# Prologue schedule: which first-pass slots carry the later batches' g products, and where the scalar engine takes the first row of maxima among its copies

A Trainium2 kernel in raw Bass, reviewed for correctness before it was run.

## The reference

~~~python
import numpy as np
import jax
import jax.numpy as jnp
def _softmax(x, axis=-1):
    return jax.nn.softmax(x, axis=axis)
def _gelu(x):
    return jax.nn.gelu(x, approximate=True)
def _silu(x):
    return jax.nn.silu(x)
def _sigmoid(x):
    return jax.nn.sigmoid(x)
def _layernorm(x, axis=-1, eps=1e-05):
    m = jnp.mean(x, axis=axis, keepdims=True)
    v = jnp.var(x, axis=axis, keepdims=True)
    return (x - m) / jnp.sqrt(v + eps)
def _scatter_add(tgt, idx, src, axis=0):
    return tgt.at[idx].add(src)
def _segment_sum(src, seg, n):
    return jax.ops.segment_sum(src, seg, n)
kernel_name = 'mk_xattn_ffn_d1_seqx_r8_7a9b1c'
def setup_inputs(seed: int=0):
    np.random.seed(seed)
    _w = jnp.asarray
    def _rec_inputs():
        import jax
        import jax.numpy as jnp
        _rk = jax.random.key(seed)
        x = -0.0002928 + 1 * jax.random.normal(jax.random.fold_in(_rk, 1), (8, 56, 128), jnp.float32)
        _lenS = 56 - jax.random.randint(jax.random.fold_in(_rk, 7), (8,), 0, max(1, 56 // 4) + 1, jnp.int32)
        _lenS2 = 1500 - jax.random.randint(jax.random.fold_in(_rk, 8), (8,), 0, max(1, 1500 // 4) + 1, jnp.int32)
        _ctx_768P = jax.random.normal(jax.random.fold_in(_rk, 11), (8, 16, 96), jnp.float32)
        _ctx_768c = jax.random.dirichlet(jax.random.fold_in(_rk, 511), 0.3 * jnp.ones((16,), jnp.float32), (8, 1500))
        _ctx_768t = jnp.einsum('bsk,bkd->bsd', _ctx_768c, _ctx_768P)
        _ctx_768t = _ctx_768t * jax.lax.rsqrt(jnp.mean(jnp.square(_ctx_768t)) + 1e-12) * 0.953939
        ctx_768 = 2.09791e-05 + 1.00001 * (_ctx_768t + 0.3 * jax.random.normal(jax.random.fold_in(_rk, 611), (8, 1500, 96), jnp.float32))
        return (x, ctx_768)
    x, ctx_768 = _rec_inputs()
    def _L0_xattn_setup():
        import jax, jax.numpy as jnp
        import numpy as np
        N_HEADS = 16
        D_HEAD = 64
        key = jax.random.key(seed)
        ks = jax.random.split(key, 7)
        B, SQ, SKV = (2, 256, 256)
        D_MODEL, D_COND, D_ATTN = (128, 96, N_HEADS * D_HEAD)
        return {'x': jax.random.normal(ks[0], (B, SQ, D_MODEL), jnp.float32), 'cond': jax.random.normal(ks[1], (B, SKV, D_COND), jnp.float32), 'w_q': jax.random.normal(ks[2], (D_MODEL, D_ATTN), jnp.float32) * D_MODEL ** (-0.5), 'w_k': jax.random.normal(ks[3], (D_COND, D_ATTN), jnp.float32) * D_COND ** (-0.5), 'w_v': jax.random.normal(ks[4], (D_COND, D_ATTN), jnp.float32) * D_COND ** (-0.5), 'w_out': jax.random.normal(ks[5], (D_ATTN, D_MODEL), jnp.float32) * D_ATTN ** (-0.5), 'b_out': jnp.zeros((D_MODEL,), jnp.float32)}
    _L0_xattn_all = _L0_xattn_setup()
    _L0_xattn_in = {k: v for k, v in _L0_xattn_all.items() if k in ('w_q', 'w_k', 'w_v', 'w_out', 'b_out')}
    del _L0_xattn_all
    def _L0_ffn_setup():
        import jax, jax.numpy as jnp
        import numpy as np
        INT8_MAX = 127.0
        def _absmax_scale(x, axes):
            amax = jnp.max(jnp.abs(x), axis=axes, keepdims=True)
            return jnp.maximum(amax, 1e-12) / INT8_MAX
        key = jax.random.key(seed)
        k1, k2 = jax.random.split(key)
        lhs = jax.random.normal(k1, (4, 1024, 128), dtype=jnp.float32)
        rhs = jax.random.normal(k2, (128, 128), dtype=jnp.float32)
        return {'lhs': lhs, 'rhs': rhs}
    _L0_ffn_all = _L0_ffn_setup()
    _L0_ffn_in = {k: v for k, v in _L0_ffn_all.items() if k in ('rhs',)}
    del _L0_ffn_all
    return {'x': x, 'ctx_768': ctx_768, 'L0_xattn_w_q': _L0_xattn_in['w_q'], 'L0_xattn_w_k': _L0_xattn_in['w_k'], 'L0_xattn_w_v': _L0_xattn_in['w_v'], 'L0_xattn_w_out': _L0_xattn_in['w_out'], 'L0_xattn_b_out': _L0_xattn_in['b_out'], 'L0_ffn_rhs': _L0_ffn_in['rhs']}
def reference(x, ctx_768, L0_xattn_w_q, L0_xattn_w_k, L0_xattn_w_v, L0_xattn_w_out, L0_xattn_b_out, L0_ffn_rhs):
    import jax
    import jax.numpy as jnp
    def _L0_xattn_ref(x, cond, w_q, w_k, w_v, w_out, b_out):
        import jax, jax.numpy as jnp
        import numpy as np
        N_HEADS = 16
        D_HEAD = 64
        B, SQ, _ = x.shape
        SKV = cond.shape[1]
        scale = D_HEAD ** (-0.5)
        q = (x @ w_q).reshape(B, SQ, N_HEADS, D_HEAD)
        k = (cond @ w_k).reshape(B, SKV, N_HEADS, D_HEAD)
        v = (cond @ w_v).reshape(B, SKV, N_HEADS, D_HEAD)
        attn = jnp.einsum('bqhd,bkhd->bhqk', q, k) * scale
        attn = jax.nn.softmax(attn, axis=-1)
        out = jnp.einsum('bhqk,bkhd->bqhd', attn, v).reshape(B, SQ, N_HEADS * D_HEAD)
        return out @ w_out + b_out
    def _L0_ffn_ref(lhs, rhs):
        import jax, jax.numpy as jnp
        import numpy as np
        INT8_MAX = 127.0
        def _absmax_scale(x, axes):
            amax = jnp.max(jnp.abs(x), axis=axes, keepdims=True)
            return jnp.maximum(amax, 1e-12) / INT8_MAX
        lhs_scale = _absmax_scale(lhs, (2,))
        rhs_scale = _absmax_scale(rhs, (0,))
        q_lhs = jnp.clip(jnp.round(lhs / lhs_scale), -INT8_MAX, INT8_MAX).astype(jnp.int8)
        q_rhs = jnp.clip(jnp.round(rhs / rhs_scale), -INT8_MAX, INT8_MAX).astype(jnp.int8)
        acc = jax.lax.dot_general(q_lhs, q_rhs, (((2,), (0,)), ((), ())), preferred_element_type=jnp.int32)
        return acc.astype(jnp.float32) * lhs_scale * rhs_scale
    x = x + _L0_xattn_ref(_layernorm(x, axis=-1), ctx_768, L0_xattn_w_q, L0_xattn_w_k, L0_xattn_w_v, L0_xattn_w_out, L0_xattn_b_out)
    x = x + _L0_ffn_ref(_layernorm(x, axis=-1), L0_ffn_rhs)
    return x
_drawn_inputs = setup_inputs
def setup_inputs(seed=0):
    import zlib
    import numpy as np
    out = dict(_drawn_inputs(seed))
    spreads = {'L0_xattn_b_out': (0.0, 0.1)}
    factors = {}
    for name, (base, spread) in spreads.items():
        noise = np.random.default_rng([zlib.crc32(name.encode()), seed]).standard_normal(out[name].shape)
        drawn = base * np.exp(spread * noise) if base else spread * noise
        out[name] = jnp.asarray(drawn.astype(out[name].dtype))
    for name, factor in factors.items():
        out[name] = (out[name] * factor).astype(out[name].dtype)
    return out
~~~

## The kernel before

This version passed the check below.

Parts that the change does not touch are left out, as marked.

~~~python
from contextlib import ExitStack
import concourse.bass as bass
from concourse import mybir
F32 = mybir.dt.float32
F16 = mybir.dt.float16
BF16 = mybir.dt.bfloat16
ALU = mybir.AluOpType
ACT = mybir.ActivationFunctionType
AX = mybir.AxisListType
B, Q, D = 8, 56, 128
KV, DC = 1500, 96
H, DH = 16, 64
KP = 125
NT = KV // KP
ROWS = H * Q
HALF = ROWS // 2
NR = ROWS // 128
NC = 3
TC = NT // NC
CW = KV // NC
CN = 2 * DC + 1
PAIR = 2 * Q
NP = B // 2
REST = (B - 2) * Q
HG = H // 2
LAG = 2
NPB = 4
G_UP = 16.0
G_DOWN = DH ** -0.5 / G_UP
EPS = 1e-5
QMAX = 127.0
ROUND = 1.5 * 2.0 ** 23
TAIL_WARM = {("ut", 0): 10, ("ut", 1): 3, ("ft", 0): 16}
WARM_UP = 10
NFFN = 10
TILES = [(j, h) for j in range(NT) for h in (0, 1)]
LO_DVE = [(j, 0) for j in range(NT) if j not in (0, 2, 7, 10)]
LO_DVE_LAST = [(j, h) for j, h in TILES if h == 0 or j % 2 == 1]
CT = [(0, 0, "ct", 0), (0, 1, "ct", 1), (1, 0, "ct", 2)]
G = [(1, 1, "g", 0), (2, 0, "g", 1)]
WEIGHTS = [(2, 1, "wv", 0), (2, 2, "wv", 1), (4, 1, "m", 0), (5, 0, "m", 1), (11, 0, "m", 2), (11, 2, "m", 3)]
UT = [(4, 0, "ut", 0), (4, 1, "ut", 1)]
RHS = [(4, 0, "rhs", 0), (6, 0, "rhs", 1)]
OUT = [(5, 0, "out", 0), (5, 2, "out", 1), (11, 0, "ft", 0), (11, 2, "fm", 0)]
MAX_AT = [(3, 0), (3, 1), (3, 2), (4, 2), (5, 1), (5, 2), (6, 0), (6, 1), (6, 2), (7, 0), (7, 1),
          (7, 2), (8, 0), (8, 1), (8, 2), (9, 0), (9, 1), (9, 2), (10, 0), (10, 1), (10, 2)]
MAXES = [(j, a, "max", m) for m, (j, a) in enumerate(MAX_AT)]
MROW = [(8, 2, "mrow", 0), (11, 1, "mrow", 1)]
MROW_AFTER = [3 * NC + 2, NR * NC - 1]
EIGHT_HEADS = [slice(0, 8, 2), slice(1, 8, 2), slice(8, H, 2), slice(9, H, 2)]
G_BANKS = [-1, 2, 3, 1]
GREST_AT = [m for m in range(NR * NC) if m not in (7, 13, 16, 18, 20)]
GREST_BANKS = [1, 2, 3]
POOL_REST_LATER = 6
def in_order(*lists):
    return [(what, m, j, a) for j, a, _, what, m in
            sorted((j, a, n, what, m) for n, l in enumerate(lists) for j, a, what, m in l)]
def prepare():
    yield from (("ct", 0), ("ct", 1), ("ct", 2), ("g", 0), ("g", 1))
    for m in range(NR * NC):
        yield "max", m
        if m == MROW_AFTER[0] + 2:
            yield "mrow", 0
    yield "mrow", 1
PREP = [(what, m, 0, 0) for what, m in prepare()]
FIRST = in_order(RHS, CT, G, WEIGHTS, MAXES, MROW)
ODD = in_order(UT, CT, MAXES, MROW)
EVEN = in_order(OUT, UT, CT, MAXES, MROW)
LAST = in_order(UT)
TAIL = [("ut", 0, 0, 0), ("ut", 1, 0, 0), ("out", 0, 0, 0), ("out", 1, 0, 0), ("ft", 0, 0, 0), ("fm", 0, 0, 0)]
assert all(len(s) % 2 == 0 for s in (PREP, FIRST, ODD, EVEN, LAST, TAIL))
def uses(schedule, bank):
    return (len(schedule) + 1 - bank) // 2
class Step:
    def __init__(self, t0, schedule, i=None):
        self.t0, self.i, self.schedule = t0, i, schedule
        self.odd = t0 % 2
    def times(self, per, more=0):
        fixed = per * self.t0 + more
        return fixed if self.i is None else self.i * (2 * per) + fixed
    def pairs(self, per, more=0):
        fixed = per * ((self.t0 - 1) // 2) + more
        return fixed if self.i is None else self.i * per + fixed
    def freed(self, k):
        bank = k % 2
        fixed = uses(PREP, bank) + k // 2
        if self.t0 > 0:
            fixed += uses(FIRST, bank)
        if self.i is not None:
            if not self.odd:
                fixed += uses(ODD, bank)
            return self.i * (uses(ODD, bank) + uses(EVEN, bank)) + fixed
        if self.t0 > 0:
            fixed += 3 * (uses(ODD, bank) + uses(EVEN, bank))
        if self.t0 > B - 1:
            fixed += uses(LAST, bank)
        return fixed
class Prologue(Step):
    def __init__(self):
        super().__init__(-1, PREP)
        self.odd = 1
    def freed(self, k):
        return k // 2
def rows_of(s, dt, start, width):
    first = s.times(ROWS, dt * ROWS + start)
    return slice(first, first + width) if s.i is None else bass.ds(first, width)
def low_parts(batch):
    by_dve = LO_DVE_LAST if batch == B - 1 else LO_DVE
    return by_dve, [jh for jh in TILES if jh not in by_dve]
def at_least(eng, sem, value):
    if not isinstance(value, int) or value > 0:
        eng.wait_ge(sem, value)
def run_steps(eng, step):
    step(Step(0, FIRST))
    with eng.Fori(0, (B - 2) // 2) as i:
        step(Step(1, ODD, i))
        step(Step(2, EVEN, i))
    step(Step(B - 1, LAST))
def use_of(schedule, what, m):
    return [k for k, use in enumerate(schedule) if use[:2] == (what, m)][0]
def at(schedule, j, place):
    return [(k, what, m) for k, (what, m, jj, a) in enumerate(schedule) if (jj, a) == (j, place)]
def build(nc, x, ctx_kv, w_q, w_k, w_v, w_out, b_out, rhs, out):
    with ExitStack() as stack:
        def sb(name, shape, dt):
            return stack.enter_context(nc.sbuf_tensor(name, shape, dt))
        def psum(name, shape, dt):
            return stack.enter_context(nc.psum_tensor(name, shape, dt))
        def sem(name):
            return stack.enter_context(nc.semaphore(name))
        scores = psum("scores", [128, 2, 512], F32)
        side = psum("side", [128, 2, 512], F32)
        pc = psum("pc", [128, 4, 512], F32)
        ident = sb("ident", [128, 128], F32)
        ident16 = sb("ident16", [128, 128], F16)
        ones = sb("ones", [128, PAIR], F32)
        minus_half = sb("minus_half", [128, NP], F32)
        wq = sb("wq", [D, H * DH], F32)
        wk = sb("wk", [DC, H * DH], F32)
        wv = sb("wv", [DC, H * DH], F32)
        wo = sb("wo", [128, H // 2, D], F32)
        wqT = sb("wqT", [128, H // 2, D], F32)
        wkT = sb("wkT", [128, H // 2, DC], F32)
        wvT = sb("wvT", [128, H, DC], F32)
        G_hi = sb("G_hi", [D, H, DC], F16)
        G_lo = sb("G_lo", [D, H, DC], F16)
        M = sb("M", [DC, H, D], F32)
        bias = sb("bias", [PAIR, D], F32)
        rhs_in = sb("rhs_in", [D, D], F32)
        rhsT_q = sb("rhsT_q", [D, D], F32)
        rhsT_i = sb("rhsT_i", [D, D], F16)
        rhs_i = sb("rhs_i", [D, D], F16)
        rhs_sc = sb("rhs_sc", [D, 4], F32)
        rhs_diag = sb("rhs_diag", [D, D], F32)
        rhs_row = sb("rhs_row", [PAIR, D], F32)
        x_in = sb("x_in", [PAIR, NP, D], F32)
        xn = sb("xn", [PAIR, NP, D], F32)
        xb = sb("xb", [PAIR, NP, D], F32)
        xnT_hi = sb("xnT_hi", [D, B * Q], F16)
        xnT_lo = sb("xnT_lo", [D, B * Q], F16)
        st1 = sb("st1", [PAIR, NP, 6], F32)
        mv1 = sb("mv1", [PAIR, NP, 2], F32)
        ve1 = sb("ve1", [PAIR, NP], F32)
        rstd1 = sb("rstd1", [PAIR, NP], F32)
        g_hi = sb("g_hi", [DC, B * ROWS], F16)
        g_lo = sb("g_lo", [DC + 1, B * ROWS], F16)
        g32 = sb("g32", [DC, H, REST], F32)
        c32 = sb("c32", [KP, 2, NT, DC], F32)
        cn = sb("cn", [KP, 2, NT, CN + 1], F16)
        cT_hi = sb("cT_hi", [DC + 1, 2, KV], F16)
        cT_lo = sb("cT_lo", [DC, 2, KV], F16)
        maxes = sb("maxes", [128, NR, NC], F32)
        neg_max = sb("neg_max", [128, NR], F16)
        prob = sb("prob", [KP, NPB, ROWS], F32)
        prob_lo = sb("prob_lo", [KP, NPB, ROWS], F16)
        rsum = sb("rsum", [128, NR], F32)
        u_part = sb("u_part", [128, NR, CN], F32)
        u = sb("u", [128, NR, DC], F32)
        uT = sb("uT", [DC, H, 2, Q], F32)
        x1_part = sb("x1_part", [PAIR, D], F32)
        x1 = sb("x1", [PAIR, D], F32)
        st2 = sb("st2", [PAIR, 6], F32)
        mv2 = sb("mv2", [PAIR, 2], F32)
        ve2 = sb("ve2", [PAIR, 1], F32)
        rstd2 = sb("rstd2", [PAIR, 1], F32)
        xn2 = sb("xn2", [PAIR, D], F32)
        row_sc = sb("row_sc", [PAIR, 3], F32)
        q_a = sb("q_a", [PAIR, D], F32)
        q_b = sb("q_b", [PAIR, D], F32)
        q_i = sb("q_i", [PAIR, D], F16)
        q_iT = sb("q_iT", [D, PAIR], F16)
        y_a = sb("y_a", [PAIR, D], F32)
# ... lines 193 to 232 left out
        y_done = sem("y_done")
        def g_rest(g, head):
            return g.rearrange("c (b r) -> c b r", r=ROWS)[:, 2:B, head * Q:(head + 1) * Q]
        def add_parts(eng, s, n):
            if n < 0:
                return
            eng.wait_ge(u_part_done, s.times(2, -1 + n))
            at_least(eng, ut_full, s.times(2, -2))
            rows = slice(0, 4) if n == 0 else slice(4, NR)
            eng.tensor_tensor(u[:, rows, :], u_part[:, rows, 0:DC], u_part[:, rows, DC + 1:CN],
                              ALU.add).then_inc(u_done, 1)
# ... lines 244 to 248 left out
        def _(sp):
# ... lines 250 to 255 left out
            for b in range(2, B):
                sp.wait_ge(ct_full, NC * (b - 1))
                sp.wait_ge(c_lo_done, b - 1)
                sp.dma_start(c32[:, b % 2], c_dram[b]).then_inc(c_loaded[b % 2], 16)
# ... lines 260 to 268 left out
        def _(pe):
# ... lines 270 to 272 left out
            def transpose_c(s, k, c):
                n2 = (s.t0 + 1) % 2
                if c == 0:
                    at_least(pe, c_loaded[n2], s.times(8, 24 if not n2 else 16))
                bank = side_bank(s, k)
                for jj in range(TC):
# ... lines 279 to 281 left out
            def make_g(s, k, half):
                bank = side_bank(s, k)
                cols = slice((s.t0 + 1) * Q, (s.t0 + 2) * Q)
                for h in range(HG):
                    part, head = bank[0:DC, h * Q:(h + 1) * Q], half * HG + h
                    pe.matmul(part, G_hi[:, head, :], xnT_hi[:, cols], start=True, stop=False)
                    pe.matmul(part, G_hi[:, head, :], xnT_lo[:, cols], start=False, stop=False)
                    mm = pe.matmul(part, G_lo[:, head, :], xnT_hi[:, cols], start=False, stop=True)
                mm.then_inc(g_full, 1)
            def make_g_rest(head):
                if head >= len(GREST_BANKS):
                    pe.wait_ge(grest_copied, head - len(GREST_BANKS) + 1)
                part, cols = pc[0:DC, GREST_BANKS[head % 3], 0:REST], slice(B * Q - REST, B * Q)
                pe.matmul(part, G_hi[:, head, :], xnT_hi[:, cols], start=True, stop=False)
                pe.matmul(part, G_hi[:, head, :], xnT_lo[:, cols], start=False, stop=False)
                pe.matmul(part, G_lo[:, head, :], xnT_hi[:, cols], start=False, stop=True)\
                    .then_inc(grest_full, 1)
            def turn_wv(s, k, half):
# ... lines 300 to 314 left out
            def first_pass(s, k, m):
                n2 = (s.t0 + 1) % 2
                r, c = m // NC, m % NC
                if m == 0:
                    pe.wait_ge(ct_hi_done, s.times(NC, 2 * NC))
                    if s.t0 < 1:
                        pe.wait_ge(g_hi_done, s.times(2, 3))
                    else:
                        pe.wait_ge(grest_copied, H)
                if m == 3 * NC and s.t0 < 1:
                    pe.wait_ge(g_hi_done, s.times(2, 4))
                bank = side_bank(s, k)
                pe.matmul(bank[:, 0:CW], g_hi[:, rows_of(s, 1, r * 128, 128)],
                          cT_hi[0:DC, n2, c * CW:(c + 1) * CW], start=True, stop=True).then_inc(max_full, 1)
            def turn_max(s, k, m):
                bank = side_bank(s, k)
                pe.wait_ge(neg_max_done, s.times(2, 3 + m))
                for r in range(4 * m, min(4 * m + 4, NR)):
                    mm = pe.matmul(bank[DC:DC + 1, (r % 4) * 128:(r % 4 + 1) * 128], neg_max[:, r:r + 1],
                                   ident16[:, :], start=True, stop=True)
                mm.then_inc(mrow_full, 1)
            def turn_u(s, k, m):
                bank = side_bank(s, k)
                pe.wait_ge(u_done, s.times(2, -1 + m))
                for r in range(4 * m, min(4 * m + 4, NR)):
                    mm = pe.transpose(bank[0:DC, (r % 4) * 128:(r % 4 + 1) * 128], u[:, r, :], ident[:, :])
                mm.then_inc(ut_full, 1)
# ... lines 342 to 370 left out
            WORK = {"ct": transpose_c, "g": make_g, "wv": turn_wv, "m": make_m, "max": first_pass, "mrow": turn_max, "ut": turn_u,
# ... lines 372 to 393 left out
            def p_times_c(s, j, t0_off=0):
# ... lines 395 to 402 left out
                if j == 0:
                    pe.wait_ge(c_lo_done, s.times(1, 1 + t0_off))
                    at_least(pe, u_part_done, s.times(2, 2 * t0_off))
                for r in range(NR):
                    rows = slice(r * 128, (r + 1) * 128)
                    acc = pc[:, r % 4, (r // 4) * CN:(r // 4 + 1) * CN]
# ... lines 409 to 460 left out
            for k in (0, 1):
                transpose_c(pro, k, k)
            pe.wait_ge(w_act, 2)
            pe.wait_ge(w_dve, 2)
            for h in range(H):
                product_g(h)
                if h == HG - 1:
                    transpose_c(pro, 2, 2)
            pe.wait_ge(xnT_lo_done, 1)
            pe.wait_ge(G_lo_done, 2)
            make_g(pro, 3, 0)
            for p in range(1, NP):
                mm = turn_x(p)
            mm.then_inc(xnT_full, 1)
            pe.wait_ge(G_lo_done, 4)
            make_g(pro, 4, 1)
            pe.wait_ge(ident16_ready, 1)
            for k, (what, m, _, _) in enumerate(PREP[5:], 5):
                WORK[what](pro, k, m)
                if what == "max" and m in GREST_AT:
                    if m == 0:
                        pe.wait_ge(xnT_lo_done, 2)
                    make_g_rest(GREST_AT.index(m))
                elif what == "max":
                    keep_clock_up(1 if m < NR * NC - 1 else 3)
            pe.wait_ge(late_const, 3)
            run_steps(pe, step)
            s = Step(B, TAIL)
            for j in range(NT - LAG, NT):
                p_times_c(s, j, -1)
            for k, (what, m, _, _) in enumerate(TAIL):
                if (what, m) in TAIL_WARM:
                    keep_clock_up(TAIL_WARM[what, m])
                WORK[what](s, k, m)
        @block.scalar
        def _(act):
            act.dma_start(wq[:, :], w_q).then_inc(wq_loaded, 16)
            act.dma_start(x_in[:, 1:NP], x_dram[:, 1:NP]).then_inc(x_rest_loaded, 16)
            act.dma_start(wo[:, :, :], w_out.rearrange("(b p) n -> p b n", p=128)).then_inc(wo_loaded, 16)
            act.dma_start(bias[:, :], b_out.rearrange("(a n) -> a n", a=1).to_broadcast([PAIR, D]))\
                .then_inc(bias_loaded, 16)
            def ct_hi(s, k, c):
                act.wait_ge(ct_full, s.times(NC, NC + c + 1))
                act.activation(cT_hi[0:DC, (s.t0 + 1) % 2, c * CW:(c + 1) * CW], side[0:DC, k % 2, 0:CW],
                               ACT.Copy).then_inc(ct_hi_done, 1)
            def g_hi_half(s, k, half):
                act.wait_ge(g_full, s.times(2, 2 + half + 1))
                act.activation(g_hi[:, rows_of(s, 1, half * HALF, HALF)],
                               side[0:DC, k % 2, 0:HALF], ACT.Copy, scale=G_DOWN).then_inc(g_hi_done, 1)
            def g_rest_out(head):
                act.wait_ge(grest_full, head + 1)
                source = pc[0:DC, GREST_BANKS[head % 3], 0:REST]
                act.activation(g_rest(g_hi[:, :], head), source.rearrange("c (b q) -> c b q", q=Q), ACT.Copy,
                               scale=G_DOWN)
                act.activation(g32[:, head, :], source, ACT.Copy, scale=G_DOWN).then_inc(grest_copied, 1)
            def wv_out(s, k, half):
                act.wait_ge(wvT_zeroed, 1)
                act.wait_ge(wv_full, half + 1)
                for odd in (0, 1):
                    part = slice(DH * odd, DH * odd + DH)
                    mm = act.activation(wvT[part, 8 * half + odd:8 * half + 8:2, :],
                                        side[part, k % 2, 0:4 * DC].rearrange("p (a c) -> p a c", a=4), ACT.Copy)
                mm.then_inc(side_free[k % 2], 1)
            def m_out(s, k, n):
                act.wait_ge(m_full, n + 1)
                act.activation(M[:, 4 * n:4 * n + 4, :],
                               side[0:DC, k % 2, 0:4 * D].rearrange("p (h c) -> p h c", h=4), ACT.Copy)\
                    .then_inc(side_free[k % 2], 1)
            def max_row(s, k, m):
                if m == 0:
                    act.wait_ge(mrow_full, s.times(2, 2 + m + 1))
                    act.activation(g_lo[DC:DC + 1, rows_of(s, 1, 0, 512)], side[DC:DC + 1, k % 2, 0:512],
                                   ACT.Copy).then_inc(side_free[k % 2], 1)
            def u_turned(s, k, m):
                act.wait_ge(ut_full, s.times(2, -2 + m + 1))
                e2, split = (s.t0 - 1) % 2, 512 // Q
                rest = 512 % Q
                if m == 0:
                    act.activation(uT[:, split, e2, 0:rest], side[0:DC, k % 2, split * Q:512], ACT.Copy)
                    heads, whole = slice(0, split), side[0:DC, k % 2, 0:split * Q]
                else:
                    act.activation(uT[:, split, e2, rest:Q], side[0:DC, k % 2, 0:Q - rest], ACT.Copy)
                    heads, whole = slice(split + 1, H), side[0:DC, k % 2, Q - rest:ROWS - 512]
                act.activation(uT[:, heads, e2, :], whole.rearrange("c (h q) -> c h q", q=Q),
                               ACT.Copy).then_inc(side_free[k % 2], 1)
            def rhs_out(s, k, m):
                if m == 1:
                    act.wait_ge(rhs_full, 2)
                    act.activation(rhs_i[:, :], side[:, k % 2, 0:D // 2].bitcast(F16), ACT.Copy)
                    act.activation(rhs_row[:, :], side[0:PAIR, k % 2, D:2 * D], ACT.Copy)\
                        .then_inc(side_free[k % 2], 1)
            WORK = {"ct": ct_hi, "g": g_hi_half, "wv": wv_out, "m": m_out, "mrow": max_row, "ut": u_turned, "rhs": rhs_out}
            def side_work(s, j, place):
                for k, what, m in at(s.schedule, j, place):
                    if what in WORK:
                        WORK[what](s, k, m)
            def exp_half(s, j, half):
                act.wait_ge(scores_full, s.times(2 * NT, 2 * j + half + 1))
                at_least(act, pc_done, s.times(NT, j - NPB + 1))
                act.activation(prob[:, j % NPB, half * HALF:(half + 1) * HALF], scores[0:KP, half, 0:HALF],
                               ACT.Exp).then_inc(exp_done, 1)
            def split_c(s):
                n2 = (s.t0 + 1) % 2
                at_least(act, c_loaded[n2], s.times(8, 24 if not n2 else 16))
                at_least(act, pc_done, s.times(NT))
                act.activation(cn[:, n2, :, 0:DC], c32[:, n2], ACT.Copy).then_inc(c_hi_done, 1)
            def step(s):
                for j in range(NT):
                    side_work(s, j, 0)
                    exp_half(s, j, 0)
                    side_work(s, j, 1)
                    exp_half(s, j, 1)
                    side_work(s, j, 2)
                    if j == 2 and s.t0 < B - 1:
                        split_c(s)
            def copy_weights(full, to, bank, rows):
                act.wait_ge(w_full, full)
                act.activation(to.rearrange("p a c -> p (a c)"), bank[:, 0:4 * rows], ACT.Copy).then_inc(w_act, 1)
            def copy_g(full, heads, bank):
                act.wait_ge(w_full, full)
                act.activation(G_hi[:, heads, :], bank[:, 0:4 * DC].rearrange("p (h c) -> p h c", h=4),
                               ACT.Copy, scale=G_UP).then_inc(G_hi_done, 1)
            def copy_xnT(full, bank, cols):
                act.wait_ge(xnT_full, full)
                act.activation(xnT_hi[:, cols], bank[:, cols], ACT.Copy).then_inc(xnT_hi_done, 1)
            pro = Prologue()
            copy_weights(1, wqT[:, 0:4, :], pc[:, 0], D)
            copy_weights(3, wkT[:, 0:4, :], pc[:, 2], DC)
            copy_xnT(1, scores[:, 0], slice(0, PAIR))
            ct_hi(pro, 0, 0)
            ct_hi(pro, 1, 1)
            for n, bank in enumerate(G_BANKS):
                copy_g(5 + n, EIGHT_HEADS[n], (scores[:, 1] if bank < 0 else pc[:, bank]))
                if n == 1:
                    ct_hi(pro, 2, 2)
            g_hi_half(pro, 3, 0)
            copy_xnT(2, pc[:, 0], slice(PAIR, B * Q))
            g_hi_half(pro, 4, 1)
            for head in range(H):
                g_rest_out(head)
                if head == 12:
                    max_row(pro, use_of(PREP, "mrow", 0), 0)
            split_c(pro)
            run_steps(act, step)
            s = Step(B, TAIL)
            for m in range(2):
                u_turned(s, m, m)
        @block.vector
        def _(dve):
            def ct_lo(s, k, c):
                n2 = (s.t0 + 1) % 2
                cols = slice(c * CW, (c + 1) * CW)
                dve.wait_ge(ct_hi_done, s.times(NC, NC + c + 1))
                dve.tensor_tensor(cT_lo[:, n2, cols], side[0:DC, k % 2, 0:CW], cT_hi[0:DC, n2, cols],
                                  ALU.subtract).then_inc(side_free[k % 2], 1)
            def g_lo_half(s, k, half):
                cols = rows_of(s, 1, half * HALF, HALF)
                dve.wait_ge(g_hi_done, s.times(2, 2 + half + 1))
                dve.scalar_tensor_tensor(out=g_lo[0:DC, cols], in0=side[0:DC, k % 2, 0:HALF],
                                         scalar=G_DOWN, in1=g_hi[:, cols], op0=ALU.mult,
                                         op1=ALU.subtract).then_inc(side_free[k % 2], 1)
            def max_row(s, k, m):
                if m == 1:
                    dve.wait_ge(mrow_full, s.times(2, 2 + m + 1))
                    dve.tensor_copy(g_lo[DC:DC + 1, rows_of(s, 1, 512, ROWS - 512)],
                                    side[DC:DC + 1, k % 2, 0:ROWS - 512]).then_inc(side_free[k % 2], 1)
            def chunk_max(s, k, m):
                dve.wait_ge(max_full, s.times(NR * NC, NR * NC + m + 1))
                dve.tensor_reduce(maxes[:, m // NC, m % NC:m % NC + 1], side[:, k % 2, 0:CW], AX.X,
                                  ALU.max).then_inc(side_free[k % 2], 1)
                if m in MROW_AFTER:
                    dve.wait_ge(side_free[k % 2], s.freed(k + 2))
                    at_least(dve, mrow_full, s.times(2, 2))
                    tiles = slice(0, 4) if m == MROW_AFTER[0] else slice(4, NR)
                    dve.tensor_reduce(neg_max[:, tiles], maxes[:, tiles, :], AX.X, ALU.max,
                                      negate=True).then_inc(neg_max_done, 1)
            def take_u(s):
                dve.wait_ge(pc_done, s.times(NT))
                parts = [(slice(0, 4), pc[:, 0:4, 0:CN]), (slice(4, NR), pc[:, 0:NR - 4, CN:2 * CN])]
                for rows, acc in parts:
                    dve.reciprocal(rsum[:, rows], acc[:, :, DC]).then_inc(rsum_done, 1)
                for n, (rows, acc) in enumerate(parts):
                    if s.t0 == B:
                        add_parts(dve, s, n - 1)
                    dve.wait_ge(rsum_done, s.times(2, -2 + n + 1))
                    count = rows.stop - rows.start
                    dve.tensor_tensor(u_part[:, rows, :], acc,
                                      rsum[:, rows].rearrange("p (r a) -> p r a", a=1).to_broadcast([128, count, CN]),
                                      ALU.mult).then_inc(u_part_done, 1)
                if s.t0 == B:
                    add_parts(dve, s, 1)
            def finish_x1(s, k, m):
                dve.wait_ge(out_full, s.pairs(2, m + 1))
                if m == 0:
                    if s.i is None:
                        resid = xb[:, s.pairs(1), :]
                    else:
                        resid = xb[:, bass.ds(s.pairs(1), 1), :].rearrange("p a d -> p (a d)")
                    dve.tensor_tensor(x1_part[:, :], side[0:PAIR, k % 2, 0:D], resid, ALU.add)\
                        .then_inc(side_free[k % 2], 1)
                    return
                k0 = [kk for kk, use in enumerate(s.schedule) if use[0] == "out"][0]
                dve.wait_ge(side_free[k0 % 2], s.freed(k0 + 2))
                dve.tensor_tensor(x1[:, :], side[0:PAIR, k % 2, 0:D], x1_part[:, :], ALU.add)\
                    .then_inc(side_free[k % 2], 1)
                dve.wait_ge(side_free[k % 2], s.freed(k + 2))
                dve.bn_stats(st2[:, :], x1[:, :]).then_inc(ffn_step, 1)
            def row_moments(s):
                dve.bn_aggr(mv2[:, :], st2[:, :]).then_inc(ffn_step, 1)
                dve.wait_ge(ffn_step, s.pairs(NFFN, 2))
                dve.tensor_scalar(ve2[:, :], mv2[:, 1:2], EPS, None, ALU.add).then_inc(ffn_step, 1)
            def normalise(s):
                dve.wait_ge(rstd2_done, s.pairs(1, 1))
                dve.tensor_scalar(xn2[:, :], x1[:, :], mv2[:, 0:1], rstd2[:, :], ALU.subtract, ALU.mult)\
                    .then_inc(ffn_step, 1)
            def row_max(s):
                dve.wait_ge(ffn_step, s.pairs(NFFN, 4))
                dve.tensor_reduce(row_sc[:, 0:1], xn2[:, :], AX.X, ALU.max, apply_absolute_value=True)\
                    .then_inc(ffn_step, 1)
            def row_scale(s):
                dve.wait_ge(ffn_step, s.pairs(NFFN, 5))
                dve.tensor_scalar(row_sc[:, 1:2], row_sc[:, 0:1], 1e-12, 1.0 / QMAX, ALU.max, ALU.mult)\
                    .then_inc(ffn_step, 1)
            def row_inverse(s):
                dve.wait_ge(ffn_step, s.pairs(NFFN, 6))
                dve.reciprocal(row_sc[:, 2:3], row_sc[:, 1:2]).then_inc(ffn_step, 1)
            def clip_high(s):
                dve.wait_ge(ffn_step, s.pairs(NFFN, 7))
                dve.tensor_scalar(q_a[:, :], xn2[:, :], row_sc[:, 2:3], QMAX, ALU.mult, ALU.min)\
                    .then_inc(ffn_step, 1)
            def clip_low(s):
                dve.wait_ge(ffn_step, s.pairs(NFFN, 8))
                dve.tensor_scalar(q_b[:, :], q_a[:, :], -QMAX, ROUND, ALU.max, ALU.add).then_inc(ffn_step, 1)
            def to_integers(s):
                dve.wait_ge(ffn_step, s.pairs(NFFN, 9))
                dve.tensor_scalar(q_i[:, :], q_b[:, :], ROUND, None, ALU.subtract).then_inc(ffn_step, 1)
            QUANTISE = {(8, 0): normalise, (8, 1): row_max, (8, 2): row_scale, (9, 0): row_inverse,
                        (9, 1): clip_high, (9, 2): clip_low, (10, 0): to_integers}
            def take_qT(s, k, m):
                dve.wait_ge(ft_full, s.pairs(1, 1))
                dve.tensor_copy(q_iT[:, :], side[:, k % 2, 0:PAIR // 2].bitcast(F16))\
                    .then_inc(side_free[k % 2], 1)
            def finish_pair(s, k, m):
                dve.wait_ge(fm_full, s.pairs(1, 1))
                dve.scalar_tensor_tensor(out=y_a[:, :], in0=side[0:PAIR, k % 2, 0:D], scalar=row_sc[:, 1:2],
                                         in1=rhs_row[:, :], op0=ALU.mult, op1=ALU.mult)\
                    .then_inc(side_free[k % 2], 1)
                dve.wait_ge(side_free[k % 2], s.freed(k + 2))
                if s.i is None:
                    y_pair = y[:, s.pairs(1), :]
                else:
                    y_pair = y[:, bass.ds(s.pairs(1), 1), :].rearrange("p a d -> p (a d)")
                dve.tensor_tensor(y_pair, y_a[:, :], x1[:, :], ALU.add).then_inc(y_done, 1)
            def rhs_quantise(s, k, m):
                if m != 0:
                    return
                dve.wait_ge(rhs_full, 1)
                rt = side[:, k % 2, 0:D]
                dve.tensor_reduce(rhs_sc[:, 0:1], rt, AX.X, ALU.max, apply_absolute_value=True)\
                    .then_inc(rhs_step, 1)
                dve.wait_ge(rhs_step, 1)
                dve.tensor_scalar(rhs_sc[:, 1:2], rhs_sc[:, 0:1], 1e-12, 1.0 / QMAX, ALU.max, ALU.mult)\
                    .then_inc(rhs_step, 1)
                dve.wait_ge(rhs_step, 2)
                dve.reciprocal(rhs_sc[:, 2:3], rhs_sc[:, 1:2]).then_inc(rhs_step, 1)
                dve.wait_ge(rhs_step, 3)
                dve.tensor_scalar(rhs_diag[:, :], rt, rhs_sc[:, 2:3], QMAX, ALU.mult, ALU.min)\
                    .then_inc(side_free[k % 2], 1)
                dve.wait_ge(side_free[k % 2], s.freed(k + 2))
                dve.tensor_scalar(rhsT_q[:, :], rhs_diag[:, :], -QMAX, ROUND, ALU.max, ALU.add)\
                    .then_inc(rhs_step, 1)
                dve.wait_ge(rhs_step, 4)
                dve.tensor_scalar(rhsT_i[:, :], rhsT_q[:, :], ROUND, None, ALU.subtract).then_inc(rhs_step, 1)
                dve.tensor_scalar(rhs_diag[:, :], ident[:, :], rhs_sc[:, 1:2], None, ALU.mult)\
                    .then_inc(rhs_step, 1)
            WORK = {"ct": ct_lo, "g": g_lo_half, "max": chunk_max, "mrow": max_row, "out": finish_x1, "ft": take_qT,
                    "fm": finish_pair, "rhs": rhs_quantise}
            def side_work(s, j, place):
                for k, what, m in at(s.schedule, j, place):
                    if what in WORK:
                        WORK[what](s, k, m)
# ... lines 742 to 746 left out
            def step(s):
                for j in range(NT):
                    if j == 2 and s.t0 > 0:
                        take_u(s)
                    pair = s.t0 > 0 and not s.odd
                    side_work(s, j, 0)
                    if pair and (j, 0) in QUANTISE:
# ... lines 754 to 835 left out
        def _(pool):
# ... lines 837 to 841 left out
            def split_c(s):
                n2 = (s.t0 + 1) % 2
                pool.wait_ge(c_hi_done, s.times(1, 2))
                pool.tensor_tensor(cn[:, n2, :, DC + 1:CN], c32[:, n2], cn[:, n2, :, 0:DC],
                                   ALU.subtract).then_inc(c_lo_done, 1)
            def g_rest_lo(head):
                pool.wait_ge(grest_copied, head + 1)
                pool.tensor_tensor(g_rest(g_lo[0:DC, :], head), g32[:, head, :].rearrange("c (b q) -> c b q", q=Q),
                                   g_rest(g_hi[:, :], head), ALU.subtract).then_inc(grest_lo_done, 1)
            def row_std(s):
                pool.wait_ge(ffn_step, s.pairs(NFFN, 3))
                pool.tensor_tensor(rstd2[:, :], ve2[:, :], minus_half[0:PAIR, 0:1], ALU.pow)\
                    .then_inc(rstd2_done, 1)
            def step(s):
                for j in range(NT):
# ... lines 857 to 861 left out
                    if s.t0 == 0 and 5 <= j < 5 + POOL_REST_LATER:
                        g_rest_lo(H - POOL_REST_LATER + j - 5)
                    if j == 7 and s.t0 > 0 and not s.odd:
                        row_std(s)
                    for jh in low_parts(s.t0)[1]:
# ... lines 867 to 883 left out
            pool.tensor_tensor(xb[:, :, :], x_in[:, :, :],
                               bias[:, :].rearrange("p (a d) -> p a d", a=1).to_broadcast([PAIR, NP, D]),
                               ALU.add).then_inc(xb_ready, 1)
            for head in range(H - POOL_REST_LATER):
                g_rest_lo(head)
            split_c(Prologue())
            run_steps(pool, step)
            row_std(Step(B, TAIL))
_INS = ["x", "ctx_768", "L0_xattn_w_q", "L0_xattn_w_k", "L0_xattn_w_v", "L0_xattn_w_out", "L0_xattn_b_out",
        "L0_ffn_rhs"]
def kernel(**inputs):
# ... lines 895 to 900 left out
    for name in _INS:
        a = _np.ascontiguousarray(inputs[name])
        arrays[f"in_{name}"] = a
        args.append(nc.dram_tensor(f"in_{name}", a.shape, _mybir.dt.from_np(a.dtype), kind="ExternalInput").ap())
    args.append(nc.dram_tensor("out_y", (B, Q, D), F32, kind="ExternalOutput").ap())
# ... lines 906 to 909 left out
~~~

## The change

The prologue interleaves sixteen per-head products for batches 2 to 7 with the 21 first-pass matmuls of batch 0, and fills the five remaining slots with clock-keeping matmuls. The change moves the empty slots to 3, 7, 13, 19 and 20, so the products are spread differently and finish one slot earlier. Because fewer heads now precede the turn of the first row of maxima, the scalar engine's place for taking that row is computed from the schedule instead of being the constant 12.

~~~diff
--- before.py
+++ after.py
@@ -48,9 +48,9 @@
 MROW = [(8, 2, "mrow", 0), (11, 1, "mrow", 1)]
 MROW_AFTER = [3 * NC + 2, NR * NC - 1]
 EIGHT_HEADS = [slice(0, 8, 2), slice(1, 8, 2), slice(8, H, 2), slice(9, H, 2)]
 G_BANKS = [-1, 2, 3, 1]
-GREST_AT = [m for m in range(NR * NC) if m not in (7, 13, 16, 18, 20)]
+GREST_AT = [m for m in range(NR * NC) if m not in (3, 7, 13, 19, 20)]
 GREST_BANKS = [1, 2, 3]
 POOL_REST_LATER = 6
 def in_order(*lists):
     return [(what, m, j, a) for j, a, _, what, m in
@@ -597,9 +597,9 @@
             copy_xnT(2, pc[:, 0], slice(PAIR, B * Q))
             g_hi_half(pro, 4, 1)
             for head in range(H):
                 g_rest_out(head)
-                if head == 12:
+                if head == sum(m <= MROW_AFTER[0] + 2 for m in GREST_AT) - 2:
                     max_row(pro, use_of(PREP, "mrow", 0), 0)
             split_c(pro)
             run_steps(act, step)
             s = Step(B, TAIL)
~~~

## The check

The check is the build for the chip, then a run in the instruction-level simulator with its race detector on. The run must end, and the outputs must be finite and agree with the reference within bounds. The ways it can end:

A. it passes
B. a data race: two accesses to the same memory (SBUF, PSUM or DRAM) that nothing orders, a PSUM bank conflict among them
C. a semaphore race: a wait that different increments can meet, or an increment or clear that is not ordered with a wait and can change what the wait sees
D. deadlock or hang: instructions wait on each other for ever, whether the build finds the cycle, the simulator stops, or the run times out
E. NaN or inf turns up in an output or on the way
F. wrong values: finite, but they differ from the reference by more than the check allows
G. a read of memory that was never written or still holds another tile's data, or an access out of bounds
H. the build refuses the kernel: no space, an operand or instruction that the hardware rules do not allow, or a check of the builder such as low-precision accumulation
I. the chip stops the program with an error

## The review, before the run

**Counts.** `GREST_AT` excludes five of 21 values, so 16 remain: 0, 1, 2, 4, 5, 6, 8–12, 14–18. That equals `H`, so `make_g_rest` runs once per head and `grest_full` and `grest_copied` still reach 16. Slot 0 is still in the list, so `pe.wait_ge(xnT_lo_done, 2)` still precedes the first product.

**Place of max_row.** `MROW_AFTER[0] + 2` is 13. The list holds 11 values up to 13, so the test is `head == 9`. It is met exactly once, so `max_row` neither disappears nor repeats.

**Deadlock, the main risk.** The PE order is heads 0–10 in slots 0 to 12, clock work at 13, then `turn_max` 0, then head 11 in slot 14, head 12 in slot 15, up to head 15 in slot 18. ACT copies heads 0–9, then waits for `mrow_full` at 1.
- To reach `turn_max`, PE must issue head 10, which waits for `grest_copied` at 10 − 3 + 1 = 8. ACT has given 10 by then.
- `turn_max` waits for `neg_max_done` at 1, which DVE gives after slot 11. In the visible code that depends only on `max_full` and `side_free`.
- The `mrow` use is k = 19, on side bank 1. The next use of that bank is k = 21, slot 15, which needs ACT's `side_free[1]` increment. Heads 11 and 12 need `grest_copied` at 9 and 10, both met before `max_row`. Head 13 needs 11, which ACT gives after `max_row`.
- Any place from head 7 to head 11 would work. The old constant 12 would now hang: head 12 is issued after slot 15, which waits for the row to be taken. The computed 9 avoids this.

**PSUM reuse in pc.** Head h uses bank 1, 2 or 3 by h mod 3. Its reuse is ordered by `pe.wait_ge(grest_copied, head - len(GREST_BANKS) + 1)`, whose increment sits on ACT's second copy. The first three heads follow `pe.wait_ge(G_lo_done, 4)`. Step 0's `p_times_c` waits for `c_lo_done`. Pool gives that after `c_hi_done`, which comes from ACT's `split_c(pro)` after all sixteen copies. This is safe and unchanged.

**Side bank 1.** Uses 17 (DVE), 19 (ACT) and 21 (DVE) each wait for the previous release, so the two engines' increments of `side_free[1]` cannot trade places. The Trainium skill's PSUM page says two engines in one bank and quadrant at once collide. At use 19 ACT reads bank 1 only between `mrow_full` and its own release, when neither PE nor DVE uses that bank.

**SBUF.** `max_row` writes row `DC` of `g_lo`, columns 0–511 of batch 0. Pool's `g_rest_lo` writes partitions `0:DC` and batches 2 onward, so they do not overlap. `g32` and the rest of `g_hi` are written per head, and Pool waits for `grest_copied` at `head + 1`. Batch 2's first pass waits for all 16.

**Clock-keeping matmuls.** This deserves the least trust, because the body of `keep_clock_up` is not shown. It now runs at slots 3 and 19 instead of 16 and 18. In the tail it runs while DVE may still read all four `pc` banks, so its target is probably `scores`. The prologue's readers of `scores` are `copy_xnT(1, …)`, the G copies and their DVE counterparts. `xnT_lo_done` at 1 and `G_lo_done` at 4 cover them before slot 0, so slot 3 is as safe as slot 7. Even with `pc[:, 0]` as target, `xnT_lo_done` at 2 in slot 0 precedes slot 3. Slots 19 and 20 are followed only by PE's own later writes.

**Build and numerics.** The generator's `m` is local to it and shadows nothing harmful. `GREST_AT.index(m)` is consistent with the list. No operand shape, dtype, scale or arithmetic changes, and `len(PREP)` stays 28.

Chances: A 94%, B 2%, C 0.5%, D 2%, E 0.3%, F 0.5%, G 0.3%, H 0.3%, I 0.1%.

Forecast: A

## The result

The version passed the check.

## An earlier try

An earlier version of this change deadlocked:

~~~text
DeadlockException: Deadlock detected!
simulate(): machine quiescent with 74 timeline(s) still parked — deadlock:
  core 0 I-2467: parked on SemWait { wait: SyncWait { sync_type: semaphore, id: 135, ant_name: Some("grest_full"), wait_mode: sem_ge_imm, wait_value: Some(13), wait_reg: None }, receive_overhead_ns: 8 }
  core 0 I-2468: parked on DeviceAcquire { device: Engine { engine: Activation, component: WAIT_STAGE }, role: OTHER, parts: DeviceParts { mask: 65535, mode: 0 } }
  core 0 I-2470: parked on DeviceAcquire { device: Engine { engine: Activation, component: WAIT_STAGE }, role: OTHER, parts: DeviceParts { mask: 65535, mode: 0 } }
  core 0 I-2472: parked on DeviceAcquire { device: Engine { engine: Activation, component: WAIT_STAGE }, role: OTHER, parts: DeviceParts { mask: 65535, mode: 0 } }
  core 0 I-2473: parked on DeviceAcquire { device: Engine { engine: Activation, component: WAIT_STAGE }, role: OTHER, parts: DeviceParts { mask: 65535, mode: 0 } }
  core 0 I-2475: parked on DeviceAcquire { device: Engine { engine: Activation, component: WAIT_STAGE }, role: OTHER, parts: DeviceParts { mask: 65535, mode: 0 } }
[cut]
~~~

From that version to this one:

~~~diff
--- before.py
+++ after.py
@@ -592,19 +592,19 @@
             for n, bank in enumerate(G_BANKS):
                 copy_g(5 + n, EIGHT_HEADS[n], (scores[:, 1] if bank < 0 else pc[:, bank]))
                 if n == 1:
                     ct_hi(pro, 2, 2)
             g_hi_half(pro, 3, 0)
             copy_xnT(2, pc[:, 0], slice(PAIR, B * Q))
             g_hi_half(pro, 4, 1)
             for head in range(H):
                 g_rest_out(head)
-                if head == 12:
+                if head == sum(m <= MROW_AFTER[0] + 2 for m in GREST_AT) - 2:
                     max_row(pro, use_of(PREP, "mrow", 0), 0)
             split_c(pro)
             run_steps(act, step)
             s = Step(B, TAIL)
             for m in range(2):
                 u_turned(s, m, m)
         @block.vector
         def _(dve):
             def ct_lo(s, k, c):
~~~

## Which parts matter

Each of these was run through the same check:

- the change without its part at lines 52 to 52 (from `GREST_AT = [m for m in range(NR * NC) if m not in (7, 13, 16, 18, 20)]`) of the kernel before: passed the check
- the change without its part at lines 601 to 601 (from `if head == 12:`) of the kernel before: deadlocked ("DeadlockException: Deadlock detected! / simulate(): machine quiescent with 74 timeline(s) still parked — deadlock: /   core 0 I-2467: parked on SemWait { wait: SyncWait { sync_type: semaphore, id: 135, ant_name: Some("grest_full"), wait_mode: sem_ge_imm, wait_value: Some(13), wait_reg: None }, receive_overhead_ns: 8 }")

## Why

The change touches two instruction streams that must agree. `GREST_AT` decides in which first-pass slots PE issues the sixteen head products. The `if head == ...` line decides where ACT stops copying them to take the first row of maxima.

**The uses of `side` around the row.** `prepare()` yields five uses, then slots 0 to 13 as uses 5 to 18. `mrow` 0 is use 19, slot 14 is use 20 and slot 15 is use 21. Uses alternate between two banks by `k % 2`, so slot 15 takes the bank that `mrow` 0 held. Only ACT's `max_row`, with `.then_inc(side_free[k % 2], 1)`, frees it.

**Upper limit on ACT's place.**
- The new list has 11 values up to 13, so heads 0 to 10 precede `turn_max`. Head 11 is in slot 14 and head 12 in slot 15.
- In the PE loop `WORK[what](pro, k, m)` comes before `make_g_rest`, so head 12 stands behind the first-pass matmul of slot 15.
- ACT must therefore reach `max_row` without needing head 12, so the latest place is after head 11.

**Lower limit.** Head 10 stands before `turn_max` on PE and waits on `pe.wait_ge(grest_copied, head - len(GREST_BANKS) + 1)`, which is 8. ACT must have copied heads 0 to 7 before it waits for `mrow_full`. The workable places are thus heads 7 to 11. The expression gives 11 − 2 = 9, in the middle.

**The slip that breaks it.** The earlier try kept `if head == 12:` with the new list.
- PE order: `turn_max`, slot 14, head 11, slot 15, head 12.
- ACT order: `g_rest_out(12)`, then `max_row`.
- ACT waits at `act.wait_ge(grest_full, head + 1)` for 13, which head 12 on PE would give.
- PE is stopped earlier, at slot 15, waiting for the bank that `max_row` would free, and `max_row` stands after ACT's wait.

The report names this wait: `ant_name: Some("grest_full")` with `wait_value: Some(13)`. The run without the line-601 part deadlocked in the same way.

**Why 12 was right before.** The old list has 12 values up to 13, so head 12 sat in slot 14, on the other bank and ahead of slot 15. By the same count the old range is heads 8 to 12, and the constant was at its upper end. Moving one empty slot from after 13 to slot 3 pushed head 12 past the limit. The run with the old list and the computed line, where the expression gives 10, passed. The expression therefore holds for both lists.

**The rest.** Sixteen slots remain, so `grest_full` and `grest_copied` still end at `H`. Slot 0 stays in the list, and with it `pe.wait_ge(xnT_lo_done, 2)`. From head 3 on, the reuse of the `pc` banks is still guarded per head by `grest_copied`. The pass, with the race detector on, covers the moved `keep_clock_up` calls too.

**Not settled.** The bodies of `side_bank` and `keep_clock_up` are left out. That slot 15 waits for `side_free` in `side_bank` is inferred from the uses and the deadlock. Places 7, 8, 10 and 11 with the new list were not run. No timing is shown, so any gain in speed is open.

## On a chip

The order that decides this case rests in the code on semaphore counts and each engine's program order, but no chip run is shown. The Trainium skill's TensorE page says the array clock drops after an idle window, so whether the moved empty slots keep PE as warm as before is open; that would change time, not values.

## The review in hindsight

The forecast was right. The deciding step was to lay both streams out slot by slot: "The PE order is heads 0–10 in slots 0 to 12, clock work at 13, then `turn_max` 0, then head 11 in slot 14, head 12 in slot 15", and then to find that use 21 shares its bank with use 19.

From this and from head 10's wait for `grest_copied` at 8 came both limits, "Any place from head 7 to head 11 would work", and the statement "The old constant 12 would now hang". The earlier try and the run without the line-601 part, which are the same code and show the same report, confirm that statement; the report adds ACT's wait for `grest_full` at 13, which the review had not named.

The review called `keep_clock_up` the place deserving least trust. Its target was a guess, since the body is left out, and the guess was marked "probably". The runs put the real sensitivity in the place of `max_row`, which the review had closed with numbers. It did not work out that the old constant was already the last workable place for the old list, which would have shown how little the schedule could move.

## What to carry to other kernels

When a schedule list on one engine changes, look for literal positions in other engines' streams that were tuned to the old list. For each, work out the earliest and latest place that still lets both engines advance: here a bank's reuse gave the latest and a three-bank ring the earliest. A constant that passes may sit at the very edge of that range, so derive it from the list, as here, and check the derived place against the range too.
